# Id broadcast for the one-hot features moved from matmul to DMA, and the second top layer rewritten as a three-term float32r product

A Trainium2 kernel in raw Bass, reviewed for correctness before it was run.

## The reference

~~~python
import numpy as np
import jax
import jax.numpy as jnp
def _softmax(x, axis=-1):
    return jax.nn.softmax(x, axis=axis)
def _gelu(x):
    return jax.nn.gelu(x, approximate=True)
def _silu(x):
    return jax.nn.silu(x)
def _sigmoid(x):
    return jax.nn.sigmoid(x)
def _layernorm(x, axis=-1, eps=1e-05):
    m = jnp.mean(x, axis=axis, keepdims=True)
    v = jnp.var(x, axis=axis, keepdims=True)
    return (x - m) / jnp.sqrt(v + eps)
def _scatter_add(tgt, idx, src, axis=0):
    return tgt.at[idx].add(src)
def _segment_sum(src, seg, n):
    return jax.ops.segment_sum(src, seg, n)
kernel_name = 'mk_dlrm_tower_d1_rec_r8_fe93c4'
def setup_inputs(seed: int=0):
    np.random.seed(seed)
    _w = jnp.asarray
    def _rec_inputs():
        import jax
        import jax.numpy as jnp
        _tk = jax.random.key(seed)
        dense_ctx = jax.random.normal(jax.random.fold_in(_tk, 190), (2048, 16), jnp.float32)
        ids = jnp.stack([jax.random.randint(jax.random.fold_in(_tk, 200 + f), (2048,), 0, v, jnp.int32) for f, v in enumerate([1000, 1250, 1000, 1000, 12500, 1250, 1000, 1000, 12500, 125000, 12500, 1000, 1000, 12500, 12500, 12500, 1250, 12500, 1000, 12500, 1000, 1000, 1000, 1000, 12500, 1000, 1000])], axis=1)
        tbl_0 = 0.05 * jax.random.normal(jax.random.fold_in(_tk, 500 + 0), (1000, 128), jnp.float32)
        tbl_1 = 0.05 * jax.random.normal(jax.random.fold_in(_tk, 500 + 1), (1250, 128), jnp.float32)
        tbl_2 = 0.05 * jax.random.normal(jax.random.fold_in(_tk, 500 + 2), (1000, 128), jnp.float32)
        tbl_3 = 0.05 * jax.random.normal(jax.random.fold_in(_tk, 500 + 3), (1000, 128), jnp.float32)
        tbl_4 = 0.05 * jax.random.normal(jax.random.fold_in(_tk, 500 + 4), (12500, 128), jnp.float32)
        tbl_5 = 0.05 * jax.random.normal(jax.random.fold_in(_tk, 500 + 5), (1250, 128), jnp.float32)
        tbl_6 = 0.05 * jax.random.normal(jax.random.fold_in(_tk, 500 + 6), (1000, 128), jnp.float32)
        tbl_7 = 0.05 * jax.random.normal(jax.random.fold_in(_tk, 500 + 7), (1000, 128), jnp.float32)
        tbl_8 = 0.05 * jax.random.normal(jax.random.fold_in(_tk, 500 + 8), (12500, 128), jnp.float32)
        tbl_9 = 0.05 * jax.random.normal(jax.random.fold_in(_tk, 500 + 9), (125000, 128), jnp.float32)
        tbl_10 = 0.05 * jax.random.normal(jax.random.fold_in(_tk, 500 + 10), (12500, 128), jnp.float32)
        tbl_11 = 0.05 * jax.random.normal(jax.random.fold_in(_tk, 500 + 11), (1000, 128), jnp.float32)
        tbl_12 = 0.05 * jax.random.normal(jax.random.fold_in(_tk, 500 + 12), (1000, 128), jnp.float32)
        tbl_13 = 0.05 * jax.random.normal(jax.random.fold_in(_tk, 500 + 13), (12500, 128), jnp.float32)
        tbl_14 = 0.05 * jax.random.normal(jax.random.fold_in(_tk, 500 + 14), (12500, 128), jnp.float32)
        tbl_15 = 0.05 * jax.random.normal(jax.random.fold_in(_tk, 500 + 15), (12500, 128), jnp.float32)
        tbl_16 = 0.05 * jax.random.normal(jax.random.fold_in(_tk, 500 + 16), (1250, 128), jnp.float32)
        tbl_17 = 0.05 * jax.random.normal(jax.random.fold_in(_tk, 500 + 17), (12500, 128), jnp.float32)
        tbl_18 = 0.05 * jax.random.normal(jax.random.fold_in(_tk, 500 + 18), (1000, 128), jnp.float32)
        tbl_19 = 0.05 * jax.random.normal(jax.random.fold_in(_tk, 500 + 19), (12500, 128), jnp.float32)
        tbl_20 = 0.05 * jax.random.normal(jax.random.fold_in(_tk, 500 + 20), (1000, 128), jnp.float32)
        tbl_21 = 0.05 * jax.random.normal(jax.random.fold_in(_tk, 500 + 21), (1000, 128), jnp.float32)
        tbl_22 = 0.05 * jax.random.normal(jax.random.fold_in(_tk, 500 + 22), (1000, 128), jnp.float32)
        tbl_23 = 0.05 * jax.random.normal(jax.random.fold_in(_tk, 500 + 23), (1000, 128), jnp.float32)
        tbl_24 = 0.05 * jax.random.normal(jax.random.fold_in(_tk, 500 + 24), (12500, 128), jnp.float32)
        tbl_25 = 0.05 * jax.random.normal(jax.random.fold_in(_tk, 500 + 25), (1000, 128), jnp.float32)
        tbl_26 = 0.05 * jax.random.normal(jax.random.fold_in(_tk, 500 + 26), (1000, 128), jnp.float32)
        _rk = jax.random.fold_in(_tk, 7)
        W_top1 = 0.0521996 * jax.random.normal(jax.random.fold_in(_tk, 801), (367, 512), jnp.float32)
        W_top2 = 0.0441942 * jax.random.normal(jax.random.fold_in(_tk, 802), (512, 256), jnp.float32)
        W_top3 = 0.0625 * jax.random.normal(jax.random.fold_in(_tk, 803), (256, 1), jnp.float32)
        b_top1 = jnp.zeros((512,), jnp.float32)
        b_top2 = jnp.zeros((256,), jnp.float32)
        return (dense_ctx, ids, tbl_0, tbl_1, tbl_2, tbl_3, tbl_4, tbl_5, tbl_6, tbl_7, tbl_8, tbl_9, tbl_10, tbl_11, tbl_12, tbl_13, tbl_14, tbl_15, tbl_16, tbl_17, tbl_18, tbl_19, tbl_20, tbl_21, tbl_22, tbl_23, tbl_24, tbl_25, tbl_26, W_top1, b_top1, W_top2, b_top2, W_top3)
    dense_ctx, ids, tbl_0, tbl_1, tbl_2, tbl_3, tbl_4, tbl_5, tbl_6, tbl_7, tbl_8, tbl_9, tbl_10, tbl_11, tbl_12, tbl_13, tbl_14, tbl_15, tbl_16, tbl_17, tbl_18, tbl_19, tbl_20, tbl_21, tbl_22, tbl_23, tbl_24, tbl_25, tbl_26, W_top1, b_top1, W_top2, b_top2, W_top3 = _rec_inputs()
    def _L0_rec_setup():
        import jax, jax.numpy as jnp
        import numpy as np
        NUM_FEATURES = 27
        EMBED_DIM = 128
        BATCH = 4096
        key = jax.random.key(seed)
        inputs = jax.random.normal(key, (BATCH, NUM_FEATURES, EMBED_DIM), dtype=jnp.float32)
        return {'inputs': inputs}
    _L0_rec_all = _L0_rec_setup()
    _L0_rec_in = {k: v for k, v in _L0_rec_all.items() if k in ()}
    del _L0_rec_all
    return {'dense_ctx': dense_ctx, 'ids': ids, 'tbl_0': tbl_0, 'tbl_1': tbl_1, 'tbl_2': tbl_2, 'tbl_3': tbl_3, 'tbl_4': tbl_4, 'tbl_5': tbl_5, 'tbl_6': tbl_6, 'tbl_7': tbl_7, 'tbl_8': tbl_8, 'tbl_9': tbl_9, 'tbl_10': tbl_10, 'tbl_11': tbl_11, 'tbl_12': tbl_12, 'tbl_13': tbl_13, 'tbl_14': tbl_14, 'tbl_15': tbl_15, 'tbl_16': tbl_16, 'tbl_17': tbl_17, 'tbl_18': tbl_18, 'tbl_19': tbl_19, 'tbl_20': tbl_20, 'tbl_21': tbl_21, 'tbl_22': tbl_22, 'tbl_23': tbl_23, 'tbl_24': tbl_24, 'tbl_25': tbl_25, 'tbl_26': tbl_26, 'W_top1': W_top1, 'b_top1': b_top1, 'W_top2': W_top2, 'b_top2': b_top2, 'W_top3': W_top3}
def reference(dense_ctx, ids, tbl_0, tbl_1, tbl_2, tbl_3, tbl_4, tbl_5, tbl_6, tbl_7, tbl_8, tbl_9, tbl_10, tbl_11, tbl_12, tbl_13, tbl_14, tbl_15, tbl_16, tbl_17, tbl_18, tbl_19, tbl_20, tbl_21, tbl_22, tbl_23, tbl_24, tbl_25, tbl_26, W_top1, b_top1, W_top2, b_top2, W_top3):
    import jax
    import jax.numpy as jnp
    def _L0_rec_ref(inputs):
        import jax, jax.numpy as jnp
        import numpy as np
        NUM_FEATURES = 27
        EMBED_DIM = 128
        BATCH = 4096
        interactions = jnp.einsum('bnd,bmd->bnm', inputs, inputs)
        n = inputs.shape[1]
        i, j = jnp.triu_indices(n, k=1)
        return interactions[:, i, j]
    e = jnp.stack([tbl_0[ids[:, 0]], tbl_1[ids[:, 1]], tbl_2[ids[:, 2]], tbl_3[ids[:, 3]], tbl_4[ids[:, 4]], tbl_5[ids[:, 5]], tbl_6[ids[:, 6]], tbl_7[ids[:, 7]], tbl_8[ids[:, 8]], tbl_9[ids[:, 9]], tbl_10[ids[:, 10]], tbl_11[ids[:, 11]], tbl_12[ids[:, 12]], tbl_13[ids[:, 13]], tbl_14[ids[:, 14]], tbl_15[ids[:, 15]], tbl_16[ids[:, 16]], tbl_17[ids[:, 17]], tbl_18[ids[:, 18]], tbl_19[ids[:, 19]], tbl_20[ids[:, 20]], tbl_21[ids[:, 21]], tbl_22[ids[:, 22]], tbl_23[ids[:, 23]], tbl_24[ids[:, 24]], tbl_25[ids[:, 25]], tbl_26[ids[:, 26]]], axis=1)
    z = _L0_rec_ref(e)
    z = z.reshape(z.shape[0], -1)
    h = jnp.concatenate([z, dense_ctx], axis=1)
    h = jnp.maximum(h @ W_top1 + b_top1, 0.0)
    h = jnp.maximum(h @ W_top2 + b_top2, 0.0)
    y = h @ W_top3
    return y
_drawn_inputs = setup_inputs
def setup_inputs(seed=0):
    import zlib
    import numpy as np
    out = dict(_drawn_inputs(seed))
    spreads = {'b_top1': (0.0, 0.1), 'b_top2': (0.0, 0.1)}
    factors = {}
    for name, (base, spread) in spreads.items():
        noise = np.random.default_rng([zlib.crc32(name.encode()), seed]).standard_normal(out[name].shape)
        drawn = base * np.exp(spread * noise) if base else spread * noise
        out[name] = jnp.asarray(drawn.astype(out[name].dtype))
    for name, factor in factors.items():
        out[name] = (out[name] * factor).astype(out[name].dtype)
    return out
~~~

## The kernel before

This version passed the check below.

~~~python
from contextlib import ExitStack
import numpy as np
import concourse.bass as bass
from concourse import mybir
F32 = mybir.dt.float32
F32R = mybir.dt.float32r
I32 = mybir.dt.int32
ALU = mybir.AluOpType
ACT = mybir.ActivationFunctionType
B = 2048
F = 27
D = 128
CTX = 16
H1, H2 = 512, 256
P = 128
MT = 256
NM = B // MT
HALF = MT // P
FS = 32
J = 4
GROUPS = -(-F // J)
ONE_HOT = (11, 12, 20, 21, 22, 23, 25, 26)
ROWS = 1000
TP = 125
TC = ROWS // TP
UF = 2
CG = 2
GU = TC // CG
GATHER = tuple(f for f in range(F) if f not in ONE_HOT)
COLUMNS = GATHER + ONE_HOT
NX = len(ONE_HOT)
ID_RUNS = sum(f - 1 not in ONE_HOT for f in ONE_HOT)
OH_SLOTS = 4
STAGES = 5
OH_UNITS = [ONE_HOT[i:i + UF] for i in range(0, NX, UF)]
QUADS = [GATHER[i:i + 4] for i in range(0, len(GATHER), 4)]
GA_UNITS = [(q, h) for h in range(HALF) for q in QUADS]
NI = len(OH_UNITS)
NJ = len(GA_UNITS)
PARTS = (range(0, len(QUADS)), range(len(QUADS), NJ))
NOG = GU * NI
assert NOG % OH_SLOTS == 0
NL = 7
NB = 8
BS = MT // NB
ZP = 4
NG = BS // 4
ORDER = [("ids", 1), ("split", 0), ("hot", 0), ("row", 0), ("ids", 2), ("row", 1), ("hot", 1), ("layer", 0),
         ("row", 2), ("layer", 1), ("ids", 3), ("hot", 2), ("row", 3), ("layer", 2), ("layer", 3),
         ("row", 4), ("hot", 3), ("ids", NI), ("row", 5), ("gram", 0), ("layer", 4), ("gram", 1),
         ("row", 6), ("row", 7), ("gram", 2), ("row", 8), ("row", 9), ("gram", 3), ("gram", 4), ("layer", 5),
         ("gram", 5), ("gram", 6), ("layer", 6), ("gram", 7)]
FIRST_ORDER = [("tables", 1), ("ids", 1), ("hot", 0), ("row", 0), ("tables", 2), ("ids", 2), ("row", 1), ("hot", 1),
               ("row", 2), ("tables", 3), ("ids", 3), ("hot", 2), ("row", 3), ("row", 4), ("hot", 3), ("w1", 0), ("w1", 1),
               ("gram", 0), ("gram", 1), ("row", 5), ("w1", 2), ("gram", 2), ("row", 6), ("w1", 3), ("gram", 3), ("row", 7),
               ("ids", NI), ("row", 8), ("row", 9), ("gram", 4), ("gram", 5), ("gram", 6), ("gram", 7)]
UNITS = [w for w in ORDER if w[0] in ("hot", "row")]
NU = len(UNITS)
assert UNITS == [w for w in FIRST_ORDER if w[0] in ("hot", "row")]
assert NU == NI + NJ and NU % 2 == 0
FIRST_HALF = 1 + max(v for v, (kind, n) in enumerate(UNITS) if kind == "hot" or n in PARTS[0])
def cover():
    at = [[q] for q in range(4)]
    for r in range(1, GROUPS):
        for q in range(4):
            at[q].append((r + 3) % GROUPS if q == (r - 1) % 4 else at[q][-1])
    return at
def layers_of(at):
    ends = [r for r in range(GROUPS) if r == GROUPS - 1 or at[r] != at[r + 1]]
    return [(min((r + 1) * J, F), at[r]) for r in reversed(ends)]
assert GROUPS == 7
COVER = cover()
PAINT = [layers_of(COVER[q]) for q in range(4)]
LAYERS = max(len(layers) for layers in PAINT)
ACT_SAMPLES = [(0, 1) for b in range(NB)]
DVE_SAMPLES = [tuple(s for s in range(4) if s not in ACT_SAMPLES[b]) for b in range(NB)]
def copies(samples, b, t=0):
    return LAYERS * sum(len(s) for s in samples) * t + LAYERS * sum(len(s) for s in samples[:b])
def known(t):
    return isinstance(t, int)
def build(nc, ids, ids_t, ctx_t, tables, w1z, b1, w2, b2, w3, out):
    ctx = ExitStack()
    with ctx:
        def sb(name, shape, dt=F32):
            return ctx.enter_context(nc.sbuf_tensor(name, shape, dt))
        def sem(name):
            return ctx.enter_context(nc.semaphore(name))
        ident = sb("ident", [P, P])
        row_of = sb("row_of", [P, TC])
        sel = sb("sel", [NX, NX, P], F32R)
        ids_rows = [sb(f"ids_rows{i}", [P, HALF, F], I32) for i in range(2)]
        ids_f = sb("ids_f", [NX, B], F32R)
        stage = sb("stage", [P, STAGES * TC * D])
        tab_hi = sb("tab_hi", [P, NX, TC, D], F32R)
        tab_lo = sb("tab_lo", [P, NX, TC, D], F32R)
        ids_sb = sb("ids_sb", [P, 2, UF * MT])
        one_hot = sb("one_hot", [P, OH_SLOTS, CG, UF * MT], F32R)
        rows = sb("rows", [P, NJ, 4, D])
        x = sb("x", [P, MT, FS])
        z = sb("z", [P, J, MT])
        z_hi = sb("z_hi", [P, J, MT], F32R)
        z_lo = sb("z_lo", [P, J, MT], F32R)
        w1_hi = sb("w1_hi", [P, J, H1], F32R)
        w1_lo = sb("w1_lo", [P, J, H1], F32R)
        w2_sb = sb("w2_sb", [P, H1 // P, H2])
        w3_sb = sb("w3_sb", [P, H2 // P])
        b1_sb = sb("b1_sb", [P, H1 // P])
        b2_sb = sb("b2_sb", [P, H2 // P])
        h1 = stage[:, 0:H1 // P * MT].rearrange("p (k b) -> p k b", b=MT)
        h2 = stage[:, H1 // P * MT:(H1 + H2) // P * MT].rearrange("p (k b) -> p k b", b=MT)
        y = sb("y", [P, B // P])
        y_rows = sb("y_rows", [B // P, P])
        ids_ps = ctx.enter_context(nc.psum_tensor("ids_ps", [P, 512], F32))
        l_ps = ctx.enter_context(nc.psum_tensor("l_ps", [P, 512], F32))
        x_ps = ctx.enter_context(nc.psum_tensor("x_ps", [P, 2, 512], F32))
        g_ps = ctx.enter_context(nc.psum_tensor("g_ps", [P, 4, 512], F32))
        ids_loaded = [sem(f"ids_loaded{i}") for i in range(2)]
        idsr_loaded = sem("idsr_loaded")
        tab_loaded = [sem(f"tab_loaded{i}") for i in range(STAGES)]
        tab_hi_done = sem("tab_hi_done")
        tab_lo_done = sem("tab_lo_done")
        w1_loaded = sem("w1_loaded")
        w1_hi_done = sem("w1_hi_done")
        w1_lo_done = sem("w1_lo_done")
        w_loaded = sem("w_loaded")
        ident_zero = sem("ident_zero")
        ident_done = sem("ident_done")
        row_done = sem("row_done")
        const_done = sem("const_done")
        pads_done = sem("pads_done")
        ids_bcast = sem("ids_bcast")
        ids_copied = sem("ids_copied")
        oh_ready = sem("oh_ready")
        oh_used = sem("oh_used")
        gathered = [sem(f"gathered{j}") for j in range(NJ)]
        transposed = sem("transposed")
        x_out = sem("x_out")
        gram_ready = sem("gram_ready")
        z_act = sem("z_act")
        z_dve = sem("z_dve")
        z_hi_done = sem("z_hi_done")
        z_lo_done = sem("z_lo_done")
        ctx_loaded = sem("ctx_loaded")
        l_ready = sem("l_ready")
        l_out = sem("l_out")
        y_turned = sem("y_turned")
        y_copied = sem("y_copied")
        y_stored = sem("y_stored")
        stage_ids = rows[0:NX, NJ - 4:NJ, :, :].rearrange("p j i d -> p (j i d)").bitcast(I32)
        assert 4 * 4 * D == B
        stage_tab = [stage[0:TP, i * TC * D:(i + 1) * TC * D] for i in range(STAGES)]
        stage_w1 = stage[:, 0:J * H1]
        def flat(table):
            return table.rearrange("p c d -> p (c d)")
        def row_slots(j):
            features, h = GA_UNITS[j]
            return [(i, f, h) for i, f in enumerate(features)]
        def layer_ps(n):
            if n < 4:
                return g_ps[:, n, 0:MT]
            if n < 6:
                return l_ps[:, (n - 4) * MT:(n - 3) * MT]
            return l_ps[:, 0:HALF]
        def macro_tiles(engine, body):
            body(0, True, False)
            with engine.Fori(1, NM - 1) as t:
                body(t, False, False)
            body(NM - 1, False, True)
        def copy_blocks(engine, copy, t, b, samples, signal):
            src = g_ps[:, 2 * (b % 2):2 * (b % 2) + 2, 0:4 * 4 * F].rearrange("p a (g s m) -> p a g s m", g=4, s=4)
            dst = z[:, :, b * BS:(b + 1) * BS].rearrange("p j (a g s) -> p a g s j", g=4, s=4)
            for n, (k, s) in enumerate((k, s) for k in range(LAYERS) for s in samples[b]):
                if k:
                    engine.wait_ge(signal, copies(samples, b, t) + n - len(samples[b]) + 1)
                for q in range(4):
                    if k < len(PAINT[q]):
                        nr, group = PAINT[q][k]
                        c, nj = group * J, min(J, F - group * J)
                        last = copy(dst[32 * q:32 * q + nr, :, :, s, 0:nj], src[32 * s:32 * s + nr, :, :, s, c:c + nj])
                last.then_inc(signal, 1)
        block = ctx.enter_context(nc.Block())
        @block.sync
        def _(sp):
            def load_ids(t, part):
                sp.dma_start(ids_rows[part][:, :, :],
                             ids.rearrange("(c p) f -> p c f", p=P)[:, bass.ds(t * HALF, HALF), :]).then_inc(ids_loaded[part], 16)
            load_ids(0, 0)
            runs = [i for i in range(NX) if i == 0 or ONE_HOT[i] != ONE_HOT[i - 1] + 1] + [NX]
            assert len(runs) == ID_RUNS + 1
            for i, end in zip(runs, runs[1:]):
                f = ONE_HOT[i]
                sp.dma_start(stage_ids[i:end, :], ids_t[f:f + end - i, :]).then_inc(idsr_loaded, 16)
            for i in range(NX):
                if i == 2:
                    load_ids(0, 1)
                if i >= STAGES:
                    sp.wait_ge(tab_lo_done, i - STAGES + 1)
                sp.dma_start(stage_tab[i % STAGES],
                             tables[ONE_HOT[i]].rearrange("(p c) d -> p (c d)", c=TC)).then_inc(tab_loaded[i % STAGES], 16)
            sp.dma_start(w2_sb[:, :, :], w2.rearrange("(k p) n -> p k n", p=P)).then_inc(w_loaded, 16)
            with nc.allow_non_contiguous_dma(reason="biases and the last layer's weights, once"):
                sp.dma_start(w3_sb[:, :], w3.rearrange("(k p) n -> p (k n)", p=P)).then_inc(w_loaded, 16)
                sp.dma_start(b1_sb[:, :], b1.rearrange("(k p) -> p k", p=P)).then_inc(w_loaded, 16)
                sp.dma_start(b2_sb[:, :], b2.rearrange("(k p) -> p k", p=P)).then_inc(w_loaded, 16)
            sp.wait_ge(tab_lo_done, NX)
            sp.dma_start(stage_w1, w1z.rearrange("p j k -> p (j k)")).then_inc(w1_loaded, 16)
            def load_context(t):
                for q in range(4):
                    sp.dma_start(z[32 * q + F:32 * q + F + CTX // 4, 0, :],
                                 ctx_t[q * CTX // 4:(q + 1) * CTX // 4, bass.ds(t * MT, MT)]).then_inc(ctx_loaded, 16)
            def body(t, first, last):
                if first:
                    sp.wait_ge(pads_done, 1)
                else:
                    sp.wait_ge(z_lo_done, ZP * t)
                    sp.nop(nofuse=True)
                load_context(t)
                if last:
                    return
                for part, units in enumerate(PARTS):
                    for j in units:
                        sp.wait_ge(gathered[j], 16 * len(row_slots(j)) * (t + 1))
                        sp.nop(nofuse=True)
                    load_ids(t + 1, part)
            macro_tiles(sp, body)
        @block.gpsimd
        def _(pool):
            pool.memset(ident[:, :], 0.0).then_inc(ident_zero, 1)
            pool.wait_ge(ident_zero, 1)
            pool.affine_select(out=ident[:, :], in_=ident[:, :], compare_op=ALU.not_equal, fill=1.0,
                               base=0, pattern=[[-1, P]], channel_multiplier=1).then_inc(ident_done, 1)
            pool.iota(row_of[:, :], pattern=[[1, TC]], base=0, channel_multiplier=TC,
                      allow_small_or_imprecise_dtypes=True).then_inc(row_done, 1)
            def body(t, first, last):
                for j in range(NJ):
                    if first and j == NJ - 4:
                        pool.wait_ge(const_done, 3)
                    part = int(j in PARTS[1])
                    if j in (PARTS[0][0], PARTS[1][0]):
                        pool.wait_ge(ids_loaded[part], 16 * t + 16)
                        pool.nop(nofuse=True)
                    if not first:
                        pool.wait_ge(transposed, NJ * (t - 1) + j + 1)
                        pool.nop(nofuse=True)
                    for i, f, h in row_slots(j):
                        pool.indirect_dma_start(
                            out=rows[:, j, i, :], out_offset=None, in_=tables[f][:, :],
                            in_offset=bass.IndirectOffsetOnAxis(ap=ids_rows[part][:, h, f:f + 1], axis=0),
                        ).then_inc(gathered[j], 16)
            macro_tiles(pool, body)
        @block.vector
        def _(dve):
            dve.wait_ge(ident_done, 1)
            dve.tensor_copy(sel[:, :, :], ident[0:NX, 0:NX].unsqueeze(2).to_broadcast([NX, NX, P])).then_inc(const_done, 1)
            dve.memset(z[:, :, :], 0.0).then_inc(pads_done, 1)
            dve.wait_ge(idsr_loaded, 16 * ID_RUNS)
            dve.tensor_copy(ids_f[:, 0:MT], stage_ids[:, 0:MT]).then_inc(const_done, 1)
            dve.memset(x[:, :, F:FS], 0.0).then_inc(pads_done, 1)
            dve.wait_ge(row_done, 1)
            def split_tables(u):
                for i in range(2 * u, 2 * u + 2):
                    dve.wait_ge(tab_hi_done, i + 1)
                    dve.tensor_tensor(flat(tab_lo[0:TP, i, :, :]), stage_tab[i % STAGES],
                                      flat(tab_hi[0:TP, i, :, :]).bitcast(F32), ALU.subtract).then_inc(tab_lo_done, 1)
            def make_one_hots(t, u):
                dve.wait_ge(ids_copied, NI * t + u + 1)
                for g in range(GU):
                    at = GU * u + g
                    if not (known(t) and t == 0 and at < OH_SLOTS):
                        dve.wait_ge(oh_used, NOG * t + at - OH_SLOTS + 1)
                    for c in range(CG):
                        last = dve.tensor_scalar(one_hot[0:TP, at % OH_SLOTS, c, :], ids_sb[0:TP, u % 2, :],
                                                 row_of[0:TP, g * CG + c:g * CG + c + 1], None, ALU.is_equal)
                    last.then_inc(oh_ready, 1)
            def split_z(t, part):
                dve.wait_ge(z_hi_done, ZP * t + part + 1)
                cols = slice(part * MT // ZP, (part + 1) * MT // ZP)
                dve.tensor_tensor(z_lo[:, :, cols], z[:, :, cols], z_hi[:, :, cols].bitcast(F32),
                                  ALU.subtract).then_inc(z_lo_done, 1)
            def body(t, first, last):
                for kind, n in FIRST_ORDER if first else ORDER:
                    if kind == "tables":
                        split_tables(n)
                    elif kind == "ids" and n < NI:
                        make_one_hots(t, n)
                    elif kind == "split":
                        for part in range(ZP):
                            split_z(t - 1, part)
                    elif kind == "ids" and not last:
                        make_one_hots(t + 1, 0)
                    elif kind == "w1":
                        dve.wait_ge(w1_hi_done, n + 1)
                        dve.tensor_tensor(w1_lo[:, n, :], stage_w1[:, n * H1:(n + 1) * H1], w1_hi[:, n, :].bitcast(F32),
                                          ALU.subtract).then_inc(w1_lo_done, 1)
                    elif kind == "gram":
                        dve.wait_ge(gram_ready, NB * t + n + 1)
                        copy_blocks(dve, dve.tensor_copy, t, n, DVE_SAMPLES, z_dve)
                        if last and n and n % (NB // ZP) == 0:
                            split_z(t, n * ZP // NB - 1)
            make_one_hots(0, 0)
            split_tables(0)
            dve.tensor_copy(ids_f[:, MT:B], stage_ids[:, MT:B]).then_inc(const_done, 1)
            macro_tiles(dve, body)
            split_z(NM - 1, ZP - 1)
        @block.scalar
        def _(act):
            def split_tables(u):
                for i in range(2 * u, 2 * u + 2):
                    act.wait_ge(tab_loaded[i % STAGES], 16 * (i // STAGES + 1))
                    act.copy(flat(tab_hi[0:TP, i, :, :]), stage_tab[i % STAGES]).then_inc(tab_hi_done, 1)
            def copy_ids(t, u):
                act.wait_ge(ids_bcast, NI * t + u + 1)
                if u > 1:
                    act.wait_ge(oh_ready, NOG * t + GU * (u - 1))
                elif u == 1 and not (known(t) and t == 0):
                    act.wait_ge(oh_ready, NOG * t)
                act.copy(ids_sb[:, u % 2, :], ids_ps[:, :]).then_inc(ids_copied, 1)
            def copy_x(t, v):
                kind, n = UNITS[v]
                if kind == "hot":
                    act.wait_ge(oh_used, NOG * t + GU * (n + 1))
                    unit, s0, ns = OH_UNITS[n], 0, MT
                else:
                    act.wait_ge(transposed, NJ * t + n + 1)
                    unit, h = GA_UNITS[n]
                    s0, ns = h * P, P
                c = COLUMNS.index(unit[0])
                assert COLUMNS[c:c + len(unit)] == tuple(unit)
                act.copy(x[:, s0:s0 + ns, c:c + len(unit)],
                         x_ps[:, v % 2, 0:len(unit) * ns].rearrange("p (f b) -> p b f", b=ns)).then_inc(x_out, 1)
            def layer_out(t, n):
                if known(t) and t == 0 and n == 0:
                    act.wait_ge(w_loaded, 16 * 4)
                act.wait_ge(l_ready, NL * t + n + 1)
                ps = layer_ps(n)
                if n < 4:
                    act.activation(h1[:, n, :], ps, ACT.Relu, bias=b1_sb[:, n:n + 1]).then_inc(l_out, 1)
                elif n < 6:
                    act.activation(h2[:, n - 4, :], ps, ACT.Relu, bias=b2_sb[:, n - 4:n - 3]).then_inc(l_out, 1)
                else:
                    act.copy(y[:, bass.ds(t * HALF, HALF)], ps).then_inc(l_out, 1)
            def split_z(t, part):
                act.wait_ge(z_act, copies(ACT_SAMPLES, (part + 1) * NB // ZP, t))
                act.wait_ge(z_dve, copies(DVE_SAMPLES, (part + 1) * NB // ZP, t))
                act.wait_ge(ctx_loaded, 64 * t + 64)
                cols = slice(part * MT // ZP, (part + 1) * MT // ZP)
                act.copy(z_hi[:, :, cols], z[:, :, cols]).then_inc(z_hi_done, 1)
            def body(t, first, last):
                v = 0
                for kind, n in FIRST_ORDER if first else ORDER:
                    if kind == "ids" and not (last and n == NI):
                        copy_ids(t, n)
                    if kind == "tables":
                        split_tables(n)
                    if kind in ("hot", "row"):
                        copy_x(t, v)
                        v += 1
                    elif kind == "layer":
                        layer_out(t - 1, n)
                    elif kind == "w1":
                        if n == 0:
                            act.wait_ge(w1_loaded, 16)
                        act.copy(w1_hi[:, n, :], stage_w1[:, n * H1:(n + 1) * H1]).then_inc(w1_hi_done, 1)
                    elif kind == "split":
                        for part in range(ZP):
                            split_z(t - 1, part)
                    elif kind == "gram":
                        act.wait_ge(gram_ready, NB * t + n + 1)
                        copy_blocks(act, act.copy, t, n, ACT_SAMPLES, z_act)
                        if last and n and n % (NB // ZP) == 0:
                            split_z(t, n * ZP // NB - 1)
            copy_ids(0, 0)
            split_tables(0)
            macro_tiles(act, body)
            split_z(NM - 1, ZP - 1)
            for n in range(NL):
                layer_out(NM - 1, n)
            act.wait_ge(y_turned, 1)
            act.copy(y_rows[:, :], g_ps[0:B // P, 0, 0:P]).then_inc(y_copied, 1)
            act.wait_ge(y_copied, 1)
            act.dma_start(out.rearrange("(i p) o -> i (p o)", p=P), y_rows[:, :]).then_inc(y_stored, 16)
            act.wait_ge(y_stored, 16)
        @block.tensor
        def _(pe):
            def broadcast_ids(t, u):
                if known(t) and t == 0:
                    if u:
                        pe.wait_ge(ids_copied, u)
                else:
                    pe.wait_ge(ids_copied, NI * t + u)
                pe.nop(nofuse=True)
                for i in range(len(OH_UNITS[u])):
                    last = pe.matmul(ids_ps[:, i * MT:(i + 1) * MT], sel[:, UF * u + i, :],
                                     ids_f[:, bass.ds(t * MT, MT)], start=True, stop=True)
                last.then_inc(ids_bcast, 1)
            def x_bank_free(t, v):
                if not (known(t) and t == 0 and v < 2):
                    pe.wait_ge(x_out, NU * t + v - 1)
            def hot_unit(t, v, u):
                x_bank_free(t, v)
                for i in range(UF):
                    if known(t) and t == 0:
                        pe.wait_ge(tab_lo_done, UF * u + i + 1)
                    dst = x_ps[:, v % 2, i * MT:(i + 1) * MT]
                    for c in range(TC):
                        at = GU * u + c // CG
                        if i == 0 and c % CG == 0:
                            pe.wait_ge(oh_ready, NOG * t + at + 1)
                        hot = one_hot[0:TP, at % OH_SLOTS, c % CG, i * MT:(i + 1) * MT]
                        pe.matmul(dst, tab_hi[0:TP, UF * u + i, c, :], hot, start=(c == 0), stop=False)
                        last = pe.matmul(dst, tab_lo[0:TP, UF * u + i, c, :], hot, start=False, stop=(c == TC - 1))
                        if i == UF - 1 and c % CG == CG - 1:
                            last.then_inc(oh_used, 1)
            def row_unit(t, v, j):
                x_bank_free(t, v)
                n = len(row_slots(j))
                pe.wait_ge(gathered[j], 16 * n * t + 16 * n)
                for i, _, _ in row_slots(j):
                    last = pe.transpose(x_ps[:, v % 2, i * P:(i + 1) * P], rows[:, j, i, :], ident[:, :])
                last.then_inc(transposed, 1)
            def layer(t, n):
                dst = layer_ps(n)
                if n < 4:
                    cols = slice(n * P, (n + 1) * P)
                    if n == 0:
                        pe.wait_ge(z_hi_done, ZP * t + ZP)
                    for j in range(J):
                        pe.matmul(dst, w1_hi[:, j, cols], z_hi[:, j, :], start=(j == 0), stop=False)
                    for j in range(J):
                        pe.matmul(dst, w1_lo[:, j, cols], z_hi[:, j, :], start=False, stop=False)
                    if n == 0:
                        pe.wait_ge(z_lo_done, ZP * t + ZP)
                    for j in range(J):
                        last = pe.matmul(dst, w1_hi[:, j, cols], z_lo[:, j, :], start=False, stop=(j == J - 1))
                elif n < 6:
                    cols = slice((n - 4) * P, (n - 3) * P)
                    if n == 5:
                        pe.wait_ge(l_out, NL * t + 5)
                    for k in range(H1 // P):
                        if n == 4:
                            pe.wait_ge(l_out, NL * t + k + 1)
                        last = pe.matmul(dst, w2_sb[:, k, cols], h1[:, k, :], start=(k == 0), stop=(k == H1 // P - 1))
                else:
                    pe.wait_ge(l_out, NL * t + 6)
                    for h in range(HALF):
                        for k in range(H2 // P):
                            last = pe.matmul(dst[:, h:h + 1], h2[:, k, h * P:(h + 1) * P], w3_sb[:, k:k + 1],
                                             start=(k == 0), stop=(k == H2 // P - 1))
                last.then_inc(l_ready, 1)
            def gram_batch(t, b):
                if not (known(t) and t == 0 and b < 2):
                    pe.wait_ge(z_act, copies(ACT_SAMPLES, b - 1, t) if b else copies(ACT_SAMPLES, NB - 1, t - 1))
                    pe.wait_ge(z_dve, copies(DVE_SAMPLES, b - 1, t) if b else copies(DVE_SAMPLES, NB - 1, t - 1))
                for g in range(NG):
                    s0 = b * BS + 4 * g
                    last = pe.matmul(g_ps[:, 2 * (b % 2) + g // 4, (g % 4) * 4 * F:(g % 4 + 1) * 4 * F],
                                     x[:, s0:s0 + 4, :].rearrange("p b f -> p (b f)"), x[:, s0:s0 + 4, 0:F],
                                     start=True, stop=True)
                last.then_inc(gram_ready, 1)
            def body(t, first, last):
                v = 0
                for kind, n in FIRST_ORDER if first else ORDER:
                    if kind == "ids":
                        if n < NI:
                            broadcast_ids(t, n)
                        elif not last:
                            if first:
                                pe.wait_ge(const_done, 3)
                            broadcast_ids(t + 1, 0)
                    elif kind == "hot":
                        hot_unit(t, v, n)
                        v += 1
                    elif kind == "row":
                        row_unit(t, v, n)
                        v += 1
                    elif kind == "gram":
                        if first and n == 0:
                            pe.wait_ge(pads_done, 2)
                        if n == 0:
                            pe.wait_ge(x_out, NU * t + FIRST_HALF)
                        elif n == NB // 2:
                            pe.wait_ge(x_out, NU * t + NU)
                        if not first and n < 2:
                            pe.wait_ge(l_out, NL * t - NL + 2 * n + 2)
                        gram_batch(t, n)
                    elif kind == "layer":
                        layer(t - 1, n)
            pe.wait_ge(ident_done, 1)
            pe.wait_ge(const_done, 2)
            broadcast_ids(0, 0)
            macro_tiles(pe, body)
            for n in range(NL):
                layer(NM - 1, n)
            pe.wait_ge(l_out, NL * NM)
            pe.transpose(g_ps[0:B // P, 0, 0:P], y[:, :], ident[:, :]).then_inc(y_turned, 1)
def w1_rows():
    unused = F * (F - 1) // 2 + CTX
    at = np.full((4, 32, J), unused)
    for q in range(4):
        for n in range(F):
            group = COVER[q][n // J]
            for j in range(min(J, F - group * J)):
                m = group * J + j
                if group != n // J or n < m:
                    a, b = sorted((COLUMNS[n], COLUMNS[m]))
                    at[q, n, j] = a * F - a * (a + 1) // 2 + b - a - 1
        at[q, F:F + CTX // 4, 0] = F * (F - 1) // 2 + np.arange(q * CTX // 4, (q + 1) * CTX // 4)
    assert sorted(at[at < unused]) == list(range(unused))
    return at.reshape(P, J)
def kernel(**inputs):
    import concourse.bacc as bacc
    from concourse.bass_utils import run_bass_kernel_spmd as run
    nc = bacc.Bacc("TRN2", target_bir_lowering=False, num_devices=1)
    arrays = {}
    def given(name, a):
        a = np.ascontiguousarray(a)
        arrays["in_" + name] = a
        return nc.dram_tensor("in_" + name, a.shape, mybir.dt.from_np(a.dtype), kind="ExternalInput").ap()
    w1 = np.asarray(inputs["W_top1"])
    w1z = np.concatenate([w1, np.zeros((1, H1), w1.dtype)])[w1_rows()]
    ids = np.asarray(inputs["ids"])
    args = [given("ids", ids), given("ids_t", ids.T), given("ctx_t", np.asarray(inputs["dense_ctx"]).T),
            [given(f"tbl_{f}", inputs[f"tbl_{f}"]) for f in range(F)],
            given("w1z", w1z), given("b_top1", inputs["b_top1"]), given("W_top2", inputs["W_top2"]),
            given("b_top2", inputs["b_top2"]), given("W_top3", inputs["W_top3"])]
    out = nc.dram_tensor("out_0", (B, 1), F32, kind="ExternalOutput").ap()
    build(nc, *args, out)
    r = run(nc, [arrays], core_ids=[0])
    return r.results[0]["out_0"]
~~~

## The change

The ids of the eight one-hot features are now replicated to 125 partitions by a zero-step DMA into a four-unit int32 buffer. This replaces the selector matmul, its PSUM bank and the ACT copies. The SP queue refills each unit for the next macro tile once its one-hots are made. The second top layer runs in float32r with weights and activations split into high and low parts, like the first layer, and `w2` is staged through the free part of `stage`.

~~~diff
--- before.py
+++ after.py
@@ -28,12 +28,12 @@
 GU = TC // CG
 GATHER = tuple(f for f in range(F) if f not in ONE_HOT)
 COLUMNS = GATHER + ONE_HOT
 NX = len(ONE_HOT)
-ID_RUNS = sum(f - 1 not in ONE_HOT for f in ONE_HOT)
 OH_SLOTS = 4
 STAGES = 5
 OH_UNITS = [ONE_HOT[i:i + UF] for i in range(0, NX, UF)]
+assert all(unit == tuple(range(unit[0], unit[0] + UF)) for unit in OH_UNITS)
 QUADS = [GATHER[i:i + 4] for i in range(0, len(GATHER), 4)]
 GA_UNITS = [(q, h) for h in range(HALF) for q in QUADS]
 NI = len(OH_UNITS)
 NJ = len(GA_UNITS)
@@ -51,9 +51,9 @@
          ("row", 6), ("row", 7), ("gram", 2), ("row", 8), ("row", 9), ("gram", 3), ("gram", 4), ("layer", 5),
          ("gram", 5), ("gram", 6), ("layer", 6), ("gram", 7)]
 FIRST_ORDER = [("tables", 1), ("ids", 1), ("hot", 0), ("row", 0), ("tables", 2), ("ids", 2), ("row", 1), ("hot", 1),
                ("row", 2), ("tables", 3), ("ids", 3), ("hot", 2), ("row", 3), ("row", 4), ("hot", 3), ("w1", 0), ("w1", 1),
-               ("gram", 0), ("gram", 1), ("row", 5), ("w1", 2), ("gram", 2), ("row", 6), ("w1", 3), ("gram", 3), ("row", 7),
+               ("gram", 0), ("gram", 1), ("row", 5), ("w1", 2), ("gram", 2), ("row", 6), ("w1", 3), ("gram", 3), ("row", 7), ("w2", 0),
                ("ids", NI), ("row", 8), ("row", 9), ("gram", 4), ("gram", 5), ("gram", 6), ("gram", 7)]
 UNITS = [w for w in ORDER if w[0] in ("hot", "row")]
 NU = len(UNITS)
 assert UNITS == [w for w in FIRST_ORDER if w[0] in ("hot", "row")]
@@ -86,51 +86,51 @@
         def sem(name):
             return ctx.enter_context(nc.semaphore(name))
         ident = sb("ident", [P, P])
         row_of = sb("row_of", [P, TC])
-        sel = sb("sel", [NX, NX, P], F32R)
         ids_rows = [sb(f"ids_rows{i}", [P, HALF, F], I32) for i in range(2)]
-        ids_f = sb("ids_f", [NX, B], F32R)
+        ids_sb = sb("ids_sb", [P, NI, UF, MT], I32)
         stage = sb("stage", [P, STAGES * TC * D])
         tab_hi = sb("tab_hi", [P, NX, TC, D], F32R)
         tab_lo = sb("tab_lo", [P, NX, TC, D], F32R)
-        ids_sb = sb("ids_sb", [P, 2, UF * MT])
         one_hot = sb("one_hot", [P, OH_SLOTS, CG, UF * MT], F32R)
         rows = sb("rows", [P, NJ, 4, D])
         x = sb("x", [P, MT, FS])
         z = sb("z", [P, J, MT])
         z_hi = sb("z_hi", [P, J, MT], F32R)
         z_lo = sb("z_lo", [P, J, MT], F32R)
         w1_hi = sb("w1_hi", [P, J, H1], F32R)
         w1_lo = sb("w1_lo", [P, J, H1], F32R)
-        w2_sb = sb("w2_sb", [P, H1 // P, H2])
+        w2_hi = sb("w2_hi", [P, H1 // P, H2], F32R)
+        w2_lo = sb("w2_lo", [P, H1 // P, H2], F32R)
         w3_sb = sb("w3_sb", [P, H2 // P])
         b1_sb = sb("b1_sb", [P, H1 // P])
         b2_sb = sb("b2_sb", [P, H2 // P])
         h1 = stage[:, 0:H1 // P * MT].rearrange("p (k b) -> p k b", b=MT)
         h2 = stage[:, H1 // P * MT:(H1 + H2) // P * MT].rearrange("p (k b) -> p k b", b=MT)
+        h1_hi = sb("h1_hi", [P, H1 // P, MT], F32R)
+        h1_lo = sb("h1_lo", [P, H1 // P, MT], F32R)
         y = sb("y", [P, B // P])
         y_rows = sb("y_rows", [B // P, P])
-        ids_ps = ctx.enter_context(nc.psum_tensor("ids_ps", [P, 512], F32))
         l_ps = ctx.enter_context(nc.psum_tensor("l_ps", [P, 512], F32))
         x_ps = ctx.enter_context(nc.psum_tensor("x_ps", [P, 2, 512], F32))
         g_ps = ctx.enter_context(nc.psum_tensor("g_ps", [P, 4, 512], F32))
         ids_loaded = [sem(f"ids_loaded{i}") for i in range(2)]
-        idsr_loaded = sem("idsr_loaded")
+        hot_ids_loaded = [sem(f"hot_ids_loaded{u}") for u in range(NI)]
         tab_loaded = [sem(f"tab_loaded{i}") for i in range(STAGES)]
         tab_hi_done = sem("tab_hi_done")
         tab_lo_done = sem("tab_lo_done")
         w1_loaded = sem("w1_loaded")
         w1_hi_done = sem("w1_hi_done")
         w1_lo_done = sem("w1_lo_done")
+        w2_loaded = sem("w2_loaded")
+        w2_hi_done = sem("w2_hi_done")
+        w2_lo_done = sem("w2_lo_done")
         w_loaded = sem("w_loaded")
         ident_zero = sem("ident_zero")
         ident_done = sem("ident_done")
         row_done = sem("row_done")
-        const_done = sem("const_done")
         pads_done = sem("pads_done")
-        ids_bcast = sem("ids_bcast")
-        ids_copied = sem("ids_copied")
         oh_ready = sem("oh_ready")
         oh_used = sem("oh_used")
         gathered = [sem(f"gathered{j}") for j in range(NJ)]
         transposed = sem("transposed")
@@ -142,15 +142,16 @@
         z_lo_done = sem("z_lo_done")
         ctx_loaded = sem("ctx_loaded")
         l_ready = sem("l_ready")
         l_out = sem("l_out")
+        h1_hi_done = sem("h1_hi_done")
+        h1_lo_done = sem("h1_lo_done")
         y_turned = sem("y_turned")
         y_copied = sem("y_copied")
         y_stored = sem("y_stored")
-        stage_ids = rows[0:NX, NJ - 4:NJ, :, :].rearrange("p j i d -> p (j i d)").bitcast(I32)
-        assert 4 * 4 * D == B
         stage_tab = [stage[0:TP, i * TC * D:(i + 1) * TC * D] for i in range(STAGES)]
         stage_w1 = stage[:, 0:J * H1]
+        stage_w2 = stage[:, J * H1:J * H1 + H1 // P * H2]
         def flat(table):
             return table.rearrange("p c d -> p (c d)")
         def row_slots(j):
             features, h = GA_UNITS[j]
@@ -183,46 +184,62 @@
         def _(sp):
             def load_ids(t, part):
                 sp.dma_start(ids_rows[part][:, :, :],
                              ids.rearrange("(c p) f -> p c f", p=P)[:, bass.ds(t * HALF, HALF), :]).then_inc(ids_loaded[part], 16)
+            def load_hot_ids(t, u):
+                f = OH_UNITS[u][0]
+                sp.dma_start(ids_sb[0:TP, u, :, :],
+                             ids_t[f:f + UF, bass.ds(t * MT, MT)].unsqueeze(0).to_broadcast([TP, UF, MT])
+                             ).then_inc(hot_ids_loaded[u], 16)
             load_ids(0, 0)
-            runs = [i for i in range(NX) if i == 0 or ONE_HOT[i] != ONE_HOT[i - 1] + 1] + [NX]
-            assert len(runs) == ID_RUNS + 1
-            for i, end in zip(runs, runs[1:]):
-                f = ONE_HOT[i]
-                sp.dma_start(stage_ids[i:end, :], ids_t[f:f + end - i, :]).then_inc(idsr_loaded, 16)
+            load_hot_ids(0, 0)
             for i in range(NX):
                 if i == 2:
-                    load_ids(0, 1)
+                    load_hot_ids(0, 1)
                 if i >= STAGES:
                     sp.wait_ge(tab_lo_done, i - STAGES + 1)
                 sp.dma_start(stage_tab[i % STAGES],
                              tables[ONE_HOT[i]].rearrange("(p c) d -> p (c d)", c=TC)).then_inc(tab_loaded[i % STAGES], 16)
-            sp.dma_start(w2_sb[:, :, :], w2.rearrange("(k p) n -> p k n", p=P)).then_inc(w_loaded, 16)
+                if i == STAGES - 1:
+                    load_ids(0, 1)
+                    for u in range(2, NI):
+                        load_hot_ids(0, u)
             with nc.allow_non_contiguous_dma(reason="biases and the last layer's weights, once"):
                 sp.dma_start(w3_sb[:, :], w3.rearrange("(k p) n -> p (k n)", p=P)).then_inc(w_loaded, 16)
                 sp.dma_start(b1_sb[:, :], b1.rearrange("(k p) -> p k", p=P)).then_inc(w_loaded, 16)
                 sp.dma_start(b2_sb[:, :], b2.rearrange("(k p) -> p k", p=P)).then_inc(w_loaded, 16)
             sp.wait_ge(tab_lo_done, NX)
             sp.dma_start(stage_w1, w1z.rearrange("p j k -> p (j k)")).then_inc(w1_loaded, 16)
+            sp.dma_start(stage_w2.rearrange("p (k n) -> p k n", n=H2),
+                         w2.rearrange("(k p) n -> p k n", p=P)).then_inc(w2_loaded, 16)
             def load_context(t):
                 for q in range(4):
                     sp.dma_start(z[32 * q + F:32 * q + F + CTX // 4, 0, :],
                                  ctx_t[q * CTX // 4:(q + 1) * CTX // 4, bass.ds(t * MT, MT)]).then_inc(ctx_loaded, 16)
+            def next_ids(t, part):
+                for j in PARTS[part]:
+                    sp.wait_ge(gathered[j], 16 * len(row_slots(j)) * (t + 1))
+                    sp.nop(nofuse=True)
+                load_ids(t + 1, part)
+            def next_hot_ids(t, u):
+                sp.wait_ge(oh_ready, NOG * t + GU * (u + 1))
+                sp.nop(nofuse=True)
+                load_hot_ids(t + 1, u)
             def body(t, first, last):
+                if not last:
+                    next_hot_ids(t, 0)
+                    next_ids(t, 0)
                 if first:
                     sp.wait_ge(pads_done, 1)
                 else:
                     sp.wait_ge(z_lo_done, ZP * t)
                     sp.nop(nofuse=True)
                 load_context(t)
-                if last:
-                    return
-                for part, units in enumerate(PARTS):
-                    for j in units:
-                        sp.wait_ge(gathered[j], 16 * len(row_slots(j)) * (t + 1))
-                        sp.nop(nofuse=True)
-                    load_ids(t + 1, part)
+                if not last:
+                    next_hot_ids(t, 1)
+                    next_hot_ids(t, 2)
+                    next_ids(t, 1)
+                    next_hot_ids(t, 3)
             macro_tiles(sp, body)
         @block.gpsimd
         def _(pool):
             pool.memset(ident[:, :], 0.0).then_inc(ident_zero, 1)
@@ -232,10 +249,8 @@
             pool.iota(row_of[:, :], pattern=[[1, TC]], base=0, channel_multiplier=TC,
                       allow_small_or_imprecise_dtypes=True).then_inc(row_done, 1)
             def body(t, first, last):
                 for j in range(NJ):
-                    if first and j == NJ - 4:
-                        pool.wait_ge(const_done, 3)
                     part = int(j in PARTS[1])
                     if j in (PARTS[0][0], PARTS[1][0]):
                         pool.wait_ge(ids_loaded[part], 16 * t + 16)
                         pool.nop(nofuse=True)
@@ -249,35 +264,36 @@
                         ).then_inc(gathered[j], 16)
             macro_tiles(pool, body)
         @block.vector
         def _(dve):
-            dve.wait_ge(ident_done, 1)
-            dve.tensor_copy(sel[:, :, :], ident[0:NX, 0:NX].unsqueeze(2).to_broadcast([NX, NX, P])).then_inc(const_done, 1)
             dve.memset(z[:, :, :], 0.0).then_inc(pads_done, 1)
-            dve.wait_ge(idsr_loaded, 16 * ID_RUNS)
-            dve.tensor_copy(ids_f[:, 0:MT], stage_ids[:, 0:MT]).then_inc(const_done, 1)
             dve.memset(x[:, :, F:FS], 0.0).then_inc(pads_done, 1)
             dve.wait_ge(row_done, 1)
             def split_tables(u):
                 for i in range(2 * u, 2 * u + 2):
                     dve.wait_ge(tab_hi_done, i + 1)
                     dve.tensor_tensor(flat(tab_lo[0:TP, i, :, :]), stage_tab[i % STAGES],
                                       flat(tab_hi[0:TP, i, :, :]).bitcast(F32), ALU.subtract).then_inc(tab_lo_done, 1)
             def make_one_hots(t, u):
-                dve.wait_ge(ids_copied, NI * t + u + 1)
+                dve.wait_ge(hot_ids_loaded[u], 16 * t + 16)
+                ids_u = ids_sb[0:TP, u, :, :].rearrange("p f b -> p (f b)")
                 for g in range(GU):
                     at = GU * u + g
                     if not (known(t) and t == 0 and at < OH_SLOTS):
                         dve.wait_ge(oh_used, NOG * t + at - OH_SLOTS + 1)
                     for c in range(CG):
-                        last = dve.tensor_scalar(one_hot[0:TP, at % OH_SLOTS, c, :], ids_sb[0:TP, u % 2, :],
+                        last = dve.tensor_scalar(one_hot[0:TP, at % OH_SLOTS, c, :], ids_u,
                                                  row_of[0:TP, g * CG + c:g * CG + c + 1], None, ALU.is_equal)
                     last.then_inc(oh_ready, 1)
             def split_z(t, part):
                 dve.wait_ge(z_hi_done, ZP * t + part + 1)
                 cols = slice(part * MT // ZP, (part + 1) * MT // ZP)
                 dve.tensor_tensor(z_lo[:, :, cols], z[:, :, cols], z_hi[:, :, cols].bitcast(F32),
                                   ALU.subtract).then_inc(z_lo_done, 1)
+            def split_h1(t, n):
+                dve.wait_ge(h1_hi_done, 4 * t + n + 1)
+                dve.tensor_tensor(h1_lo[:, n, :], h1[:, n, :], h1_hi[:, n, :].bitcast(F32),
+                                  ALU.subtract).then_inc(h1_lo_done, 1)
             def body(t, first, last):
                 for kind, n in FIRST_ORDER if first else ORDER:
                     if kind == "tables":
                         split_tables(n)
@@ -291,31 +307,31 @@
                     elif kind == "w1":
                         dve.wait_ge(w1_hi_done, n + 1)
                         dve.tensor_tensor(w1_lo[:, n, :], stage_w1[:, n * H1:(n + 1) * H1], w1_hi[:, n, :].bitcast(F32),
                                           ALU.subtract).then_inc(w1_lo_done, 1)
+                    elif kind == "w2":
+                        dve.wait_ge(w2_hi_done, 1)
+                        dve.tensor_tensor(flat(w2_lo[:, :, :]), stage_w2, flat(w2_hi[:, :, :]).bitcast(F32),
+                                          ALU.subtract).then_inc(w2_lo_done, 1)
+                    elif kind == "layer" and n < 4:
+                        split_h1(t - 1, n)
                     elif kind == "gram":
                         dve.wait_ge(gram_ready, NB * t + n + 1)
                         copy_blocks(dve, dve.tensor_copy, t, n, DVE_SAMPLES, z_dve)
                         if last and n and n % (NB // ZP) == 0:
                             split_z(t, n * ZP // NB - 1)
             make_one_hots(0, 0)
             split_tables(0)
-            dve.tensor_copy(ids_f[:, MT:B], stage_ids[:, MT:B]).then_inc(const_done, 1)
             macro_tiles(dve, body)
             split_z(NM - 1, ZP - 1)
+            for n in range(4):
+                split_h1(NM - 1, n)
         @block.scalar
         def _(act):
             def split_tables(u):
                 for i in range(2 * u, 2 * u + 2):
                     act.wait_ge(tab_loaded[i % STAGES], 16 * (i // STAGES + 1))
                     act.copy(flat(tab_hi[0:TP, i, :, :]), stage_tab[i % STAGES]).then_inc(tab_hi_done, 1)
-            def copy_ids(t, u):
-                act.wait_ge(ids_bcast, NI * t + u + 1)
-                if u > 1:
-                    act.wait_ge(oh_ready, NOG * t + GU * (u - 1))
-                elif u == 1 and not (known(t) and t == 0):
-                    act.wait_ge(oh_ready, NOG * t)
-                act.copy(ids_sb[:, u % 2, :], ids_ps[:, :]).then_inc(ids_copied, 1)
             def copy_x(t, v):
                 kind, n = UNITS[v]
                 if kind == "hot":
                     act.wait_ge(oh_used, NOG * t + GU * (n + 1))
@@ -329,13 +345,15 @@
                 act.copy(x[:, s0:s0 + ns, c:c + len(unit)],
                          x_ps[:, v % 2, 0:len(unit) * ns].rearrange("p (f b) -> p b f", b=ns)).then_inc(x_out, 1)
             def layer_out(t, n):
                 if known(t) and t == 0 and n == 0:
-                    act.wait_ge(w_loaded, 16 * 4)
+                    act.wait_ge(w_loaded, 16 * 3)
                 act.wait_ge(l_ready, NL * t + n + 1)
                 ps = layer_ps(n)
                 if n < 4:
                     act.activation(h1[:, n, :], ps, ACT.Relu, bias=b1_sb[:, n:n + 1]).then_inc(l_out, 1)
+                    act.wait_ge(l_out, NL * t + n + 1)
+                    act.copy(h1_hi[:, n, :], h1[:, n, :]).then_inc(h1_hi_done, 1)
                 elif n < 6:
                     act.activation(h2[:, n - 4, :], ps, ACT.Relu, bias=b2_sb[:, n - 4:n - 3]).then_inc(l_out, 1)
                 else:
                     act.copy(y[:, bass.ds(t * HALF, HALF)], ps).then_inc(l_out, 1)
@@ -347,10 +365,8 @@
                 act.copy(z_hi[:, :, cols], z[:, :, cols]).then_inc(z_hi_done, 1)
             def body(t, first, last):
                 v = 0
                 for kind, n in FIRST_ORDER if first else ORDER:
-                    if kind == "ids" and not (last and n == NI):
-                        copy_ids(t, n)
                     if kind == "tables":
                         split_tables(n)
                     if kind in ("hot", "row"):
                         copy_x(t, v)
@@ -360,17 +376,19 @@
                     elif kind == "w1":
                         if n == 0:
                             act.wait_ge(w1_loaded, 16)
                         act.copy(w1_hi[:, n, :], stage_w1[:, n * H1:(n + 1) * H1]).then_inc(w1_hi_done, 1)
+                    elif kind == "w2":
+                        act.wait_ge(w2_loaded, 16)
+                        act.copy(flat(w2_hi[:, :, :]), stage_w2).then_inc(w2_hi_done, 1)
                     elif kind == "split":
                         for part in range(ZP):
                             split_z(t - 1, part)
                     elif kind == "gram":
                         act.wait_ge(gram_ready, NB * t + n + 1)
                         copy_blocks(act, act.copy, t, n, ACT_SAMPLES, z_act)
                         if last and n and n % (NB // ZP) == 0:
                             split_z(t, n * ZP // NB - 1)
-            copy_ids(0, 0)
             split_tables(0)
             macro_tiles(act, body)
             split_z(NM - 1, ZP - 1)
             for n in range(NL):
@@ -381,19 +399,8 @@
             act.dma_start(out.rearrange("(i p) o -> i (p o)", p=P), y_rows[:, :]).then_inc(y_stored, 16)
             act.wait_ge(y_stored, 16)
         @block.tensor
         def _(pe):
-            def broadcast_ids(t, u):
-                if known(t) and t == 0:
-                    if u:
-                        pe.wait_ge(ids_copied, u)
-                else:
-                    pe.wait_ge(ids_copied, NI * t + u)
-                pe.nop(nofuse=True)
-                for i in range(len(OH_UNITS[u])):
-                    last = pe.matmul(ids_ps[:, i * MT:(i + 1) * MT], sel[:, UF * u + i, :],
-                                     ids_f[:, bass.ds(t * MT, MT)], start=True, stop=True)
-                last.then_inc(ids_bcast, 1)
             def x_bank_free(t, v):
                 if not (known(t) and t == 0 and v < 2):
                     pe.wait_ge(x_out, NU * t + v - 1)
             def hot_unit(t, v, u):
@@ -435,12 +442,18 @@
                 elif n < 6:
                     cols = slice((n - 4) * P, (n - 3) * P)
                     if n == 5:
                         pe.wait_ge(l_out, NL * t + 5)
+                    if n == 4:
+                        pe.wait_ge(h1_hi_done, 4 * t + 4)
                     for k in range(H1 // P):
-                        if n == 4:
-                            pe.wait_ge(l_out, NL * t + k + 1)
-                        last = pe.matmul(dst, w2_sb[:, k, cols], h1[:, k, :], start=(k == 0), stop=(k == H1 // P - 1))
+                        pe.matmul(dst, w2_hi[:, k, cols], h1_hi[:, k, :], start=(k == 0), stop=False)
+                    for k in range(H1 // P):
+                        pe.matmul(dst, w2_lo[:, k, cols], h1_hi[:, k, :], start=False, stop=False)
+                    if n == 4:
+                        pe.wait_ge(h1_lo_done, 4 * t + 4)
+                    for k in range(H1 // P):
+                        last = pe.matmul(dst, w2_hi[:, k, cols], h1_lo[:, k, :], start=False, stop=(k == H1 // P - 1))
                 else:
                     pe.wait_ge(l_out, NL * t + 6)
                     for h in range(HALF):
                         for k in range(H2 // P):
@@ -459,16 +472,9 @@
                 last.then_inc(gram_ready, 1)
             def body(t, first, last):
                 v = 0
                 for kind, n in FIRST_ORDER if first else ORDER:
-                    if kind == "ids":
-                        if n < NI:
-                            broadcast_ids(t, n)
-                        elif not last:
-                            if first:
-                                pe.wait_ge(const_done, 3)
-                            broadcast_ids(t + 1, 0)
-                    elif kind == "hot":
+                    if kind == "hot":
                         hot_unit(t, v, n)
                         v += 1
                     elif kind == "row":
                         row_unit(t, v, n)
@@ -485,10 +491,8 @@
                         gram_batch(t, n)
                     elif kind == "layer":
                         layer(t - 1, n)
             pe.wait_ge(ident_done, 1)
-            pe.wait_ge(const_done, 2)
-            broadcast_ids(0, 0)
             macro_tiles(pe, body)
             for n in range(NL):
                 layer(NM - 1, n)
             pe.wait_ge(l_out, NL * NM)
~~~

## The check

The check is the build for the chip, then a run in the instruction-level simulator with its race detector on. The run must end, and the outputs must be finite and agree with the reference within bounds. The ways it can end:

A. it passes
B. a data race: two accesses to the same memory (SBUF, PSUM or DRAM) that nothing orders, a PSUM bank conflict among them
C. a semaphore race: a wait that different increments can meet, or an increment or clear that is not ordered with a wait and can change what the wait sees
D. deadlock or hang: instructions wait on each other for ever, whether the build finds the cycle, the simulator stops, or the run times out
E. NaN or inf turns up in an output or on the way
F. wrong values: finite, but they differ from the reference by more than the check allows
G. a read of memory that was never written or still holds another tile's data, or an access out of bounds
H. the build refuses the kernel: no space, an operand or instruction that the hardware rules do not allow, or a check of the builder such as low-precision accumulation
I. the chip stops the program with an error

## The review, before the run

**Id buffer.**
- `load_hot_ids(t, u)` writes `ids_sb[0:TP, u]`, and DVE reads it after `dve.wait_ge(hot_ids_loaded[u], 16 * t + 16)`.
- Each unit has its own semaphore with one DMA in flight.
- The refill waits for `oh_ready >= NOG * t + GU * (u + 1)`. With GU=4 and NOG=16 that is 16t+4, +8, +12 and +16, exactly the count after the unit's last compare. The overwrite is ordered.
- The `OH_UNITS` pairs (11,12), (20,21), (22,23), (25,26) are consecutive, so `ids_t[f:f + UF]` picks the right rows.

**SP order and deadlock.**
- `body(t)` now waits for `oh_ready` 16t+4 and for `gathered[0..4]` of tile t before `load_context(t)`.
- Unit 0's one-hots of tile t are made in tile t-1. Those gathers need only transposes of tile t-1 and ids loaded earlier, so nothing waits on context t.
- Context t is first needed by the split in tile t+1, or by the split inside the last tile, where SP skips the refills.
- In the prologue, table 5 waits for `tab_lo_done` 1. Of the id loads, DVE needs only `hot_ids_loaded[0]` before that, and it is already issued. Units 2 and 3 and `load_ids(0, 1)` go out at i=4, before any SP wait.

**DVE order with the new `split_h1`.**
- DVE handles layer0 and layer1, then ids3, which needs `oh_used` from hot2. PE runs layer1 before hot2, and hot2 needs only ids2.
- DVE handles layer3 before ids4, and PE runs layer3 before hot3.
- PE's layer4 waits `h1_lo_done` 4t+4. DVE finishes that before its gram0 copy. There is no cycle.

**h1, h1_hi, h1_lo.**
- ACT writes `h1`, waits `l_out >= NL * t + n + 1`, then copies to `h1_hi`. DVE waits `h1_hi_done` 4t+n+1.
- For reuse, ACT's next `h1` write follows `l_ready` of layer(t+1, n). PE issues that after layer(t, 4) waited for `h1_lo_done` and after layer 5 read both halves.
- All three buffers are therefore free. Totals are 32 increments against a last wait of 32.

**w2 staging.**
- `stage_w2` is columns 2048:3072, `stage_w1` is 0:2048, and `h1`/`h2` take 0:1536, so the later reuse does not touch it.
- The load follows `sp.wait_ge(tab_lo_done, NX)`, so table slot 2 is drained.
- `w2_lo_done` has no waiter. PE's `z_hi_done` and `z_lo_done` waits follow the split on ACT and DVE in program order.

**w_loaded.** `layer_out(t - 1, 0)` first runs inside `Fori`, where `known` is false, so this wait is never emitted. The earlier version had the same gap and passed. `w3`, `b1` and `b2` still precede the `w1` load, which ACT waits for. The count 16*3 is right anyway.

**PSUM.** Seven banks are used. `l_ps` is still guarded by `l_out` before layer 5. Layer 4's `h1_hi_done` follows ACT's earlier read of `l_ps`. Banks of `g_ps` are released by `l_out` as before.

**Removed ordering.** `stage_ids` no longer aliases `rows`, so dropping the pool wait is safe. PE keeps `ident_done`, DVE keeps `row_done`, and gram keeps `pads_done` 2.

**Space.** The tensors sum to about 210,480 bytes per partition, 4 KiB more than before. The Trainium skill's SBUF page gives about 208 KiB (212,992) usable. It fits with little to spare.

**Dtypes and numerics.** `tensor_scalar` now compares an int32 stream with an fp32 `row_of` scalar. The Trainium skill's VectorE page says integers are converted to fp32, exactly below 2^24, and ids are below 1000. Products hi·hi, lo·hi and hi·lo drop only a tiny lo·lo term.

**Least trusted place.** It is the source `ids_t[f:f + UF, bass.ds(t * MT, MT)].unsqueeze(0).to_broadcast(...)`, a run-time offset under a zero-step leading dimension. Its shapes match at [125, 2, 256] and the last dimension is contiguous.

A 0.82, B 0.05, C 0.02, D 0.03, E 0.01, F 0.03, G 0.01, H 0.03, I 0.00
Forecast: A

## The result

The version passed the check.

## Why

The version before and this one both passed. No run leaves a part out, so the explanation rests on the code, and every slip below is not run.

**The id buffer.** `load_hot_ids(t + 1, u)` overwrites the ids that DVE compares for tile t. SP first runs `sp.wait_ge(oh_ready, NOG * t + GU * (u + 1))`, which is 16t+4, 16t+8, 16t+12 and 16t+16 for the four units. Each value is reached only by the last compare of that unit. With `GU * u` in its place, unit 0's wait would already be met before its compares and the refill would race them (not run). In the other direction, `dve.wait_ge(hot_ids_loaded[u], 16 * t + 16)` counts one DMA, because each unit has its own semaphore and its next load cannot be issued before the present one is consumed. With one semaphore for all four units, one unit's increments could stand in for another's (not run).

**The SP order.** The refill waits of unit 0 and of the first gather part now sit in front of `load_context(t)`; the others come after it. Unit 0's one-hots for tile t are made in tile t-1 or in the prologue. The gathers of tile t need transposes of tile t-1 and ids already loaded. Neither needs context t, so the wait closes no cycle. The last tile skips the refills.

**The h1 split.** ACT writes `h1` and then reads it. `act.wait_ge(l_out, NL * t + n + 1)` stands between them, so program order is not relied on. DVE waits for `h1_hi_done`, and PE waits for `h1_hi_done` and `h1_lo_done` at 4t+4. In the next tile ACT can write `h1` only after `l_ready`, which PE raises after layers 4 and 5 have read both halves. Without the `l_out` wait, the copy could read the old `h1` (not run).

**w2.** `stage_w2` occupies columns 2048 to 3071. `stage_w1` ends at 2048, and `h1` and `h2` end at 1536. The load follows `sp.wait_ge(tab_lo_done, NX)`, so the tables that shared those columns have been read. PE reads `w2_lo` without waiting on `w2_lo_done`. DVE wrote it in the first tile ahead of `split_z(0, ...)`, and PE's layer 0 waits for `z_lo_done`, so the write comes first.

**w_loaded.** The guard `known(t) and t == 0 and n == 0` is false at every call: tile 0 has no layers, the loop's t is not an int, and later calls have t of 6 or 7. The wait is therefore never emitted. The biases and `w3` are ordered by the later `w1` load on the same queue, whose 128 partitions give 16 engines. The Trainium skill's DMA page says each engine's semaphore increment lands only after every earlier write of that engine. ACT waits for that load, and PE's layer 6 follows ACT through `l_out`.

**Space and values.** The tensors sum to 210,480 bytes per partition, and the build accepted them. The build also accepted the int32 stream against the fp32 `row_of` scalar. Ids below 1000 are exact in fp32.

The evidence does not settle which edge the race detector credits for the biases and `w2_lo`, nor how close the outputs came to the bound.

## On a chip

A simulator pass leaves open whether the chip's float32r products round as the simulator's do, and what the timing of the zero-step id loads is; on these nothing is shown. The biases and `w3` rest on DMA completion order instead of a wait of their own, by the code and the DMA page, and no chip run is shown.

## The review in hindsight

The forecast was right. The deciding step was turning the refill wait into numbers, "exactly the count after the unit's last compare", together with following the reuse of `h1` through `l_ready`. Those are the two places where the change adds buffers written again in every tile. Checking that the moved SP waits need nothing from context t ruled out a deadlock through that load.

One step was thinner than it reads. On `w_loaded` the review found that the wait is never emitted and then wrote that the small loads "still precede the `w1` load, which ACT waits for". Being issued earlier on a queue does not by itself mean having landed. What closes it is that the later load spans 128 partitions, so it uses all 16 engines, and each engine's increment is strongly ordered after its earlier writes. A later load on fewer engines would not have covered them. The review also leaned on the earlier pass there, which shows that the detector raised nothing but does not show why.

## What to carry to other kernels

When a DMA refills a buffer on every trip, work out the release count for each slot and check that it is reached only by the last reader, and give each slot in flight its own completion semaphore. When a wait moves in front of another DMA on the same queue, check that nothing it waits for needs that DMA. Wait on each load's own semaphore; where a later load's semaphore stands in for an earlier load's, check at least that the later one runs on all the engines the earlier one used, since issue order alone is not completion.
